# A change to a kernel

A Trainium2 kernel in Tile for eight cores. Each change is traced through the code before it is run; then its result is given, and at the end why.

## The inputs

From the reference program:

~~~python
kernel_name = 'mk_flamingo_gated_d1_seqx_r4_ba1ed9'
~~~

The reference program's inputs, by name, type and shape, before any split over the cores:

~~~text
x: bfloat16 [4, 512, 512]
fside_BxS2xS2_0: bfloat16 [4, 512, 512]
ctx_1024: bfloat16 [4, 512, 256]
g_xattn: bfloat16 [1]
g_ffn: bfloat16 [1]
L0_ffn_gate_w: bfloat16 [16, 512]
L0_ffn_gate_b: bfloat16 [16]
L0_ffn_w1_shared: bfloat16 [512, 352]
L0_ffn_w2_shared: bfloat16 [352, 512]
L0_ffn_w3_shared: bfloat16 [512, 352]
L0_ffn_w1_routed: bfloat16 [16, 512, 352]
L0_ffn_w2_routed: bfloat16 [16, 352, 512]
L0_ffn_w3_routed: bfloat16 [16, 512, 352]
~~~

## The kernel

This version passes the check below.

~~~python
from concourse import mybir
import concourse.bass as bass
from concourse.masks import make_identity
F32 = mybir.dt.float32
BF16 = mybir.dt.bfloat16
FP16 = mybir.dt.float16
I16 = mybir.dt.int16
I32 = mybir.dt.int32
ALU = mybir.AluOpType
ACTF = mybir.ActivationFunctionType
AX = mybir.AxisListType
EPSQ = 1e-6
QMAX = 127.0
RND = 1536.0
NRES = 11
def input_shard_spec():
    ab = ("core_a", "core_b")
    return {
        "x": (ab, None, None),
        "fside_BxS2xS2_0": (ab, None, None),
        "ctx_1024": (ab, None, None),
    }
def rsqrt_newton(nc, pool, x, shape, tag, iters=3):
    i = pool.tile(shape, I32, name=f"{tag}_i")
    y = pool.tile(shape, F32, name=f"{tag}_y")
    u = pool.tile(shape, F32, name=f"{tag}_u")
    nc.vector.tensor_scalar(i[:], x.bitcast(I32), 1, None, ALU.arith_shift_right)
    nc.vector.tensor_scalar(y[:].bitcast(I32), i[:], -1.0, 1597463007.0, ALU.mult, ALU.add)
    for _ in range(iters):
        nc.vector.scalar_tensor_tensor(u[:], y[:], -0.5, y[:], ALU.mult, ALU.mult)
        nc.vector.tensor_tensor(u[:], u[:], x, ALU.mult)
        nc.vector.scalar_tensor_tensor(y[:], u[:], 1.5, y[:], ALU.add, ALU.mult)
    return y
def kernel(tc, ins, outs):
    nc = tc.nc
    V, S, G, T, SP = nc.vector, nc.scalar, nc.gpsimd, nc.tensor, nc.sync
    out = outs[0]
    x, guw, dw = ins["x"], ins["fside_BxS2xS2_0"], ins["ctx_1024"]
    NE, H = 16, 352
    CH = [(0, 128), (128, 128), (256, 96)]
    half = nc.vector.partition_id() % 2
    with (
        tc.sbuf_pool(name="const", bufs=1) as cp,
        tc.sbuf_pool(name="wts", bufs=1) as wp,
        tc.sbuf_pool(name="keep", bufs=1) as kp,
    ):
        xb = kp.tile([128, 4, 512], BF16, name="xb")
        wg = kp.tile([128, 4, 512], BF16, name="wg")
        wd = kp.tile([128, 4, 256], BF16, name="wd")
        for h in range(2):
            SP.dma_start(xb[:, 2 * h:2 * h + 2, :], x[0, h * 256:(h + 1) * 256, :].rearrange("(p j) d -> p j d", j=2))
        S.dma_start(wg[:], guw[0].rearrange("(j p) d -> p j d", p=128))
        S.dma_start(wd[:], dw[0].rearrange("(j p) d -> p j d", p=128))
        gcol = cp.tile([128, 2], BF16, name="gcol")
        SP.dma_start(gcol[:, 0:1], ins["g_xattn"][None, :].to_broadcast([128, 1]))
        SP.dma_start(gcol[:, 1:2], ins["g_ffn"][None, :].to_broadcast([128, 1]))
        gwr = cp.tile([16, 512], BF16, name="gwr")
        SP.dma_start(gwr[:], ins["L0_ffn_gate_w"][:, :])
        gb = cp.tile([128, 16], BF16, name="gb")
        SP.dma_start(gb[:], ins["L0_ffn_gate_b"][None, :].to_broadcast([128, 16]))
        W1, W3, W2 = [], [], []
        def load_expert(pool, e):
            if e == 0:
                s1, s3, s2 = (ins[f"L0_ffn_w{i}_shared"][:, :] for i in (1, 3, 2))
            else:
                s1, s3, s2 = (ins[f"L0_ffn_w{i}_routed"][e - 1] for i in (1, 3, 2))
            w1 = pool.tile([128, 4, H], BF16, name=f"w1_{e}")
            w3 = pool.tile([128, 4, H], BF16, name=f"w3_{e}")
            w2 = pool.tile([128, 3, 512], BF16, name=f"w2_{e}")
            SP.dma_start(w1[:], s1.rearrange("(k p) h -> p k h", p=128))
            SP.dma_start(w3[:], s3.rearrange("(k p) h -> p k h", p=128))
            SP.dma_start(w2[:, 0:2, :], s2[0:256, :].rearrange("(k p) d -> p k d", p=128))
            SP.dma_start(w2[0:96, 2, :], s2[256:352, :])
            W1.append(w1)
            W3.append(w3)
            W2.append(w2)
        for e in range(NRES):
            load_expert(wp, e)
        idf = cp.tile([128, 128], F32, name="idf")
        make_identity(nc, idf[:])
        idb = cp.tile([128, 128], BF16, name="idb")
        idh = cp.tile([128, 128], FP16, name="idh")
        G.tensor_copy(idh[:], idf[:])
        G.tensor_copy(idb[:], idf[:])
        nrnd = cp.tile([128, 1], F32, name="nrnd")
        prnd = cp.tile([128, 1], F32, name="prnd")
        epsc = cp.tile([128, 1], F32, name="epsc")
        V.memset(nrnd[:], -RND)
        V.memset(prnd[:], RND)
        V.memset(epsc[:], 1e-5)
        tg = cp.tile([128, 2], F32, name="tg")
        x1 = kp.tile([128, 2, 512], F32, name="x1")
        x2T = kp.tile([128, 4, 256], BF16, name="x2T")
        probsT = kp.tile([16, 256], BF16, name="probsT")
        with (
            tc.sbuf_pool(name="s1", bufs=1) as sp,
            tc.psum_pool(name="p1", bufs=1) as pp,
        ):
            def small(n, name, dt=F32):
                return sp.tile([128, n], dt, name=name)
            st = sp.tile([128, 4, 6], F32, name="st")
            mv = sp.tile([128, 4, 2], F32, name="mv")
            sd, rs, nmr = small(4, "sd"), small(4, "rs"), small(4, "nmr")
            xn = sp.tile([128, 4, 512], FP16, name="xn")
            xa = sp.tile([128, 4, 512], FP16, name="xa")
            wa = sp.tile([128, 4, 512], BF16, name="wa")
            wda = sp.tile([128, 4, 256], BF16, name="wda")
            for h in range(2):
                hs = slice(2 * h, 2 * h + 2)
                for j in (2 * h, 2 * h + 1):
                    V.bn_stats(st[:, j, :], xb[:, j, :])
                    V.bn_aggr(mv[:, j, :], st[:, j, :])
                S.activation(sd[:, hs], mv[:, hs, 1], ACTF.Sqrt, bias=epsc[:])
                if h == 0:
                    S.activation(wa[:], wg[:], ACTF.Abs)
            wm2 = sp.tile([128, 2, 512], BF16, name="wm2")
            wm1 = sp.tile([128, 512], BF16, name="wm1")
            V.tensor_tensor(wm2[:], wa[:, 0:2, :], wa[:, 2:4, :], ALU.max)
            V.tensor_tensor(wm1[:], wm2[:, 0, :], wm2[:, 1, :], ALU.max)
            for h in range(2):
                hs = slice(2 * h, 2 * h + 2)
                V.reciprocal(rs[:, hs], sd[:, hs])
                if h == 1:
                    V.scalar_tensor_tensor(nmr[:, hs], mv[:, hs, 0], -1.0, rs[:, hs], ALU.mult, ALU.mult)
                for j in (2 * h, 2 * h + 1):
                    V.tensor_scalar(xn[:, j, :], xb[:, j, :], mv[:, j, 0:1], rs[:, j:j + 1], ALU.subtract, ALU.mult)
                    if h == 0:
                        V.tensor_scalar(xa[:, j, :].bitcast(I16), xn[:, j, :].bitcast(I16), 0x7FFF, None, ALU.bitwise_and)
                    else:
                        S.activation(xa[:, j, :], xb[:, j, :], ACTF.Abs, bias=nmr[:, j:j + 1], scale=rs[:, j:j + 1])
            S.activation(wda[:], wd[:], ACTF.Abs)
            def col_amax_T(m, c, ident, tag):
                ps = pp.tile([128, c, 128], m.dtype, name="ca", tag="ca", bufs=2)
                for k in range(c):
                    T.transpose(ps[:, k, :], m[:, k * 128:(k + 1) * 128], ident)
                am = small(c, f"{tag}_am")
                V.tensor_reduce(am[:], ps[:], axis=AX.X, op=ALU.max)
                return am
            def inv_floor(am, c, tag):
                V.tensor_scalar(am[:], am[:], EPSQ, None, ALU.max)
                iv = small(c, f"{tag}_iv")
                V.reciprocal(iv[:], am[:])
                return iv
            xm2 = sp.tile([128, 2, 512], FP16, name="xm2")
            xm1 = sp.tile([128, 512], FP16, name="xm1")
            V.tensor_tensor(xm2[:, 0, :], xa[:, 0, :], xa[:, 1, :], ALU.max)
            V.tensor_tensor(xm2[:, 1, :], xa[:, 2, :], xa[:, 3, :], ALU.max)
            V.tensor_tensor(xm1[:], xm2[:, 0, :], xm2[:, 1, :], ALU.max)
            dm2 = sp.tile([128, 2, 256], BF16, name="dm2")
            dm1 = sp.tile([128, 256], BF16, name="dm1")
            V.tensor_tensor(dm2[:], wda[:, 0:2, :], wda[:, 2:4, :], ALU.max)
            V.tensor_tensor(dm1[:], dm2[:, 0, :], dm2[:, 1, :], ALU.max)
            awg = col_amax_T(wm1, 4, idb[:], "wg")
            awgi = inv_floor(awg, 4, "wg")
            axx = col_amax_T(xm1, 4, idh[:], "xx")
            def bcast(col, c, tag):
                ps = pp.tile([128, c * 128], F32, name=f"bc_{tag}", tag="bc", bufs=2)
                for k in range(c):
                    T.transpose(ps[:, k * 128:(k + 1) * 128], col[:, k:k + 1].to_broadcast([128, 128]), idf[:])
                return ps
            r1, s0, s1_, y1_ = (small(4, f"q1_{i}") for i in range(4))
            V.scalar_tensor_tensor(r1[:], axx[:], EPSQ, awgi[:], ALU.max, ALU.mult)
            S.activation(s0[:], r1[:], ACTF.Sqrt)
            V.tensor_scalar(s1_[:], s0[:], EPSQ, None, ALU.max)
            V.reciprocal(y1_[:], s1_[:])
            sbp = bcast(s1_, 4, "s1")
            ybp = bcast(y1_, 4, "y1")
            sb = sp.tile([128, 512], F32, name="sb")
            yb = sp.tile([128, 512], F32, name="yb")
            S.copy(sb[:], sbp[:])
            S.copy(yb[:], ybp[:])
            S.activation(tg[:], gcol[:], ACTF.Tanh)
            awd = col_amax_T(dm1, 2, idb[:], "wd")
            awdi = inv_floor(awd, 2, "wd")
            def quant(j, n, src, srca, bsb, bps, mx, iv, dst, eng):
                c = n // 128
                scr = sp.tile([128, n], BF16, name="scr", tag="scr", bufs=2)
                V.tensor_tensor_reduce(scr[:], srca, bps, 1.0, 0.0, ALU.mult, ALU.max, accum_out=mx[:, j:j + 1])
                t = sp.tile([128, n], F32, name="t", tag="t", bufs=4)
                eng.tensor_tensor(t[:], src, bsb, ALU.mult)
                V.tensor_scalar(mx[:, j:j + 1], mx[:, j:j + 1], EPSQ, 1.0 / QMAX, ALU.max, ALU.mult)
                V.reciprocal(iv[:, j:j + 1], mx[:, j:j + 1])
                q = sp.tile([128, n], FP16, name="q", tag="q", bufs=3)
                S.activation(q[:], t[:], ACTF.Identity, bias=prnd[:], scale=iv[:, j:j + 1])
                V.tensor_scalar(q[:], q[:], RND + QMAX, RND - QMAX, ALU.min, ALU.max)
                ps = pp.tile([128, c, 128], FP16, name="qT", tag="qT", bufs=2)
                for k in range(c):
                    T.transpose(ps[:, k, :], q[:, k * 128:(k + 1) * 128], idh[:])
                S.activation(dst, ps[:], ACTF.Identity, bias=nrnd[:])
            wqT = sp.tile([128, 4, 512], BF16, name="wqT")
            xqT = sp.tile([128, 4, 512], BF16, name="xqT")
            wsc, wiv, xsc, xiv = (small(4, f"sc_{i}") for i in range(4))
            for j in range(4):
                quant(j, 512, wg[:, j, :], wa[:, j, :], sb[:], sbp[:], wsc, wiv, wqT[:, :, j * 128:(j + 1) * 128], G)
            for j in range(4):
                quant(j, 512, xn[:, j, :], xa[:, j, :], yb[:], ybp[:], xsc, xiv, xqT[:, :, j * 128:(j + 1) * 128], G)
            wscp = bcast(wsc, 4, "wsc")
            wscb = sp.tile([128, 512], F32, name="wscb")
            S.copy(wscb[:], wscp[:])
            a = sp.tile([128, 4, 256], F32, name="a")
            am = sp.tile([128, 256], F32, name="am")
            aa = sp.tile([128, 4, 256], F32, name="aa")
            for j in range(4):
                ph = pp.tile([128, 512], F32, name="ph", tag="ph", bufs=2)
                for k in range(4):
                    T.matmul(ph[:], xqT[:, k, j * 128:(j + 1) * 128], wqT[:, k, :], start=(k == 0), stop=(k == 3))
                hh = sp.tile([128, 512], F32, name="hh", bufs=2)
                V.tensor_tensor(hh[:], ph[:], wscb[:], ALU.mult)
                sg = sp.tile([128, 256], F32, name="sg", bufs=2)
                S.activation(sg[:], hh[:, 0:256], ACTF.Silu, scale=xsc[:, j:j + 1])
                V.scalar_tensor_tensor(a[:, j, :], hh[:, 256:512], xsc[:, j:j + 1], sg[:], ALU.mult, ALU.mult)
                S.activation(aa[:, j, :], a[:, j, :], ACTF.Abs)
                if j == 1:
                    V.tensor_tensor(am[:], aa[:, 0, :], aa[:, 1, :], ALU.max)
                elif j > 1:
                    V.tensor_tensor(am[:], aa[:, j, :], am[:], ALU.max)
            axa = col_amax_T(am, 2, idf[:], "xa")
            r2, s2_, y2_, hlf = (small(2, f"q2_{i}") for i in range(4))
            G.memset(hlf[:], 0.5)
            V.scalar_tensor_tensor(r2[:], axa[:], EPSQ, awdi[:], ALU.max, ALU.mult)
            G.tensor_tensor(s2_[:], r2[:], hlf[:], ALU.pow)
            V.tensor_scalar(s2_[:], s2_[:], EPSQ, None, ALU.max)
            V.reciprocal(y2_[:], s2_[:])
            s2p = bcast(s2_, 2, "s2")
            y2p = bcast(y2_, 2, "y2")
            sb2 = sp.tile([128, 256], F32, name="sb2")
            S.copy(sb2[:], s2p[:])
            dqT = sp.tile([128, 2, 512], BF16, name="dqT")
            aqT = sp.tile([128, 2, 256], BF16, name="aqT")
            dsc, div = small(4, "dsc"), small(4, "div")
            asc, aiv = small(2, "asc"), small(2, "aiv")
            ao = sp.tile([128, 2, 256], F32, name="ao")
            aoa = sp.tile([128, 2, 256], F32, name="aoa")
            V.tensor_copy(ao[:], a[:, bass.ds(half * 2, 2), :])
            V.tensor_copy(aoa[:], aa[:, bass.ds(half * 2, 2), :])
            for j in range(2):
                quant(j, 256, ao[:, j, :], aoa[:, j, :], y2p[:], y2p[:], asc, aiv, aqT[:, :, j * 128:(j + 1) * 128], V)
            for j in range(4):
                quant(j, 256, wd[:, j, :], wda[:, j, :], sb2[:], s2p[:], dsc, div, dqT[:, :, j * 128:(j + 1) * 128], G)
            dscp = bcast(dsc, 4, "dsc")
            dscb = sp.tile([128, 512], F32, name="dscb")
            S.copy(dscb[:], dscp[:])
            V.tensor_scalar(asc[:], asc[:], tg[:, 0:1], None, ALU.mult)
            x2 = sp.tile([128, 2, 512], F32, name="x2")
            st2 = sp.tile([128, 2, 6], F32, name="st2")
            mv2 = sp.tile([128, 2, 2], F32, name="mv2")
            rs2, ve2, nhlf = small(2, "rs2"), small(2, "ve2"), small(2, "nhlf")
            G.memset(nhlf[:], -0.5)
            for j in range(2):
                py = pp.tile([128, 512], F32, name="py", tag="ph", bufs=2)
                for k in range(2):
                    T.matmul(py[:], aqT[:, k, j * 128:(j + 1) * 128], dqT[:, k, :], start=(k == 0), stop=(k == 1))
                yy = sp.tile([128, 512], F32, name="yy", bufs=2)
                V.tensor_tensor(yy[:], py[:], dscb[:], ALU.mult)
                V.scalar_tensor_tensor(x1[:, j, :], yy[:], asc[:, j:j + 1], xb[:, bass.ds(half * 2 + j, 1), :].rearrange("p a d -> p (a d)"), ALU.mult, ALU.add)
                V.bn_stats(st2[:, j, :], x1[:, j, :])
                V.bn_aggr(mv2[:, j, :], st2[:, j, :])
            V.tensor_scalar(ve2[:], mv2[:, :, 1], 1e-5, None, ALU.add)
            G.tensor_tensor(rs2[:], ve2[:], nhlf[:], ALU.pow)
            for j in range(2):
                V.tensor_scalar(x2[:, j, :], x1[:, j, :], mv2[:, j, 0:1], rs2[:, j:j + 1], ALU.subtract, ALU.mult)
            x2Tf = sp.tile([128, 4, 256], F32, name="x2Tf")
            for k in range(4):
                ps = pp.tile([128, 256], F32, name="x2p", tag="qT", bufs=2)
                for j in range(2):
                    T.transpose(ps[:, j * 128:(j + 1) * 128], x2[:, j, k * 128:(k + 1) * 128], idf[:])
                S.copy(x2Tf[:, k, :], ps[:])
                G.tensor_copy(x2T[:, k, :], x2Tf[:, k, :])
            gwT = sp.tile([128, 4, 16], F32, name="gwT")
            pg = pp.tile([128, 4, 16], BF16, name="pg", tag="ca", bufs=2)
            for k in range(4):
                T.transpose(pg[:, k, :], gwr[:, k * 128:(k + 1) * 128], idb[0:16, 0:16])
            V.tensor_copy(gwT[:], pg[:])
            sc = sp.tile([128, 2, 16], F32, name="sc")
            sc2 = sp.tile([128, 2, 16], F32, name="sc2")
            gbf = sp.tile([128, 16], F32, name="gbf")
            V.tensor_copy(gbf[:], gb[:])
            t8 = sp.tile([128, 2, 8], F32, name="t8")
            ssum = sp.tile([128, 2], F32, name="ssum")
            probs = sp.tile([128, 2, 16], BF16, name="probs")
            ppT = pp.tile([16, 256], BF16, name="ppT", tag="bc", bufs=2)
            for j in range(2):
                pl = pp.tile([128, 16], F32, name="pl", tag="ph", bufs=2)
                for k in range(4):
                    T.matmul(pl[:], x2Tf[:, k, j * 128:(j + 1) * 128], gwT[:, k, :], start=(k == 0), stop=(k == 3))
                S.activation(sc[:, j, :], pl[:], ACTF.Tanh, scale=0.5)
                V.tensor_scalar(sc[:, j, :], sc[:, j, :], 0.5, 0.5, ALU.mult, ALU.add)
                V.tensor_tensor(sc[:, j, :], sc[:, j, :], gbf[:], ALU.add)
                V.max(t8[:, j, :], sc[:, j, :])
                V.memset(t8[:, j, 4:8], -3e38)
                V.match_replace(sc2[:, j, :], t8[:, j, :], sc[:, j, :], -3e38)
                V.tensor_tensor(sc2[:, j, :], sc2[:, j, :], sc[:, j, :], ALU.not_equal)
                V.tensor_tensor(sc2[:, j, :], sc2[:, j, :], sc[:, j, :], ALU.mult)
                V.tensor_reduce(ssum[:, j:j + 1], t8[:, j, 0:4], axis=AX.X, op=ALU.add)
                V.reciprocal(ssum[:, j:j + 1], ssum[:, j:j + 1])
                V.tensor_scalar(probs[:, j, :], sc2[:, j, :], ssum[:, j:j + 1], None, ALU.mult)
                T.transpose(ppT[:, j * 128:(j + 1) * 128], probs[:, j, :], idb[:])
            V.tensor_copy(probsT[:], ppT[:])
        sel = cp.tile([16, 16, 128], BF16, name="sel")
        V.tensor_copy(sel[:], idb[0:16, 0:16].unsqueeze(2).to_broadcast([16, 16, 128]))
        fin = kp.tile([128, 2, 512], BF16, name="fin")
        with (
            tc.sbuf_pool(name="wts2", bufs=1, reuse_waits="tile") as wp2,
            tc.sbuf_pool(name="m1", bufs=2) as mp,
            tc.psum_pool(name="pacc", bufs=1) as pa,
            tc.psum_pool(name="ph", bufs=1) as ph_,
        ):
            for e in range(NRES, NE + 1):
                load_expert(wp2, e)
            acc = [pa.tile([128, 512], F32, name=f"acc{j}") for j in range(2)]
            for e in range(NE + 1):
                h1 = ph_.tile([128, 4, 256], F32, name="h1")
                h3 = ph_.tile([128, 4, 256], F32, name="h3")
                for wt, hp in ((W1[e], h1), (W3[e], h3)):
                    for c, (o, m) in enumerate(CH):
                        for k in range(4):
                            T.matmul(hp[0:m, c, :], wt[:, k, o:o + m], x2T[:, k, :], start=(k == 0), stop=(k == 3))
                g = mp.tile([128, 3, 256], BF16, name="g")
                if e == 0:
                    for c, (o, m) in enumerate(CH):
                        sl = mp.tile([128, 256], F32, name="sl")
                        S.activation(sl[0:m], h1[0:m, c, :], ACTF.Silu)
                        V.tensor_tensor(g[0:m, c, :], h3[0:m, c, :], sl[0:m], ALU.mult)
                else:
                    pb = ph_.tile([128, 256], F32, name="pb")
                    T.matmul(pb[:], sel[:, e - 1, :], probsT[:], start=True, stop=True)
                    hc = mp.tile([128, 3, 256], F32, name="hc")
                    for c, (o, m) in enumerate(CH):
                        S.copy(hc[0:m, c, :], h1[0:m, c, :])
                        V.tensor_tensor(hc[0:m, c, :], h3[0:m, c, :], hc[0:m, c, :], ALU.mult)
                        S.activation(hc[0:m, c, :], hc[0:m, c, :], ACTF.Silu)
                        V.tensor_tensor(g[0:m, c, :], pb[0:m, :], hc[0:m, c, :], ALU.mult)
                for j in range(2):
                    for c, (o, m) in enumerate(CH):
                        T.matmul(acc[j][:], g[0:m, c, j * 128:(j + 1) * 128], W2[e][0:m, c, :],
                                 start=(e == 0 and c == 0), stop=(e == NE and c == 2))
            for j in range(2):
                V.scalar_tensor_tensor(fin[:, j, :], acc[j][:], tg[:, 1:2], x1[:, j, :], ALU.mult, ALU.add)
        every_pool = tc.sbuf_pool(name="evp", bufs=1)
        every = every_pool.__enter__().tile([128, 8, 2, 512], BF16, name="every")
        with tc.collective(replica_groups=[list(range(8))], shared_outs=[every[:]], sems=1) as cc:
            (recv,) = cc.sems
            cc.remote_dma_broadcast_einops(every[:], fin[:], remote_sem=recv, repeat="R p j d -> S p R j d")
            cc.wait_inc(recv, 16, acquire=[every[:]])
        SP.dma_start(out[:, :, :].flatten_outer_dims().rearrange("(r p j) d -> p r (j d)", r=8, j=2),
                     every[:].rearrange("p r j d -> p r (j d)"))
        every_pool.__exit__(None, None, None)
~~~

## The check

Each version is built for the chip and then run in the instruction-level simulator with its race detector on. The run must end, and the outputs must be finite and agree with the reference within bounds. A version can fail by a data race, a semaphore race, a deadlock, NaN or inf, wrong values, a read of memory that it has not written, or a refusal by the build. The simulator fills memory that was never written with NaN and refuses most reads of bytes that still belong to an earlier tile. Tile gives a tile its slot at its first write; tiles of one tag take their slots in the order in which the code first writes them, while other ready work may be reordered; a deadlock over slots is found when the kernel is built.

## Change 1, to the kernel above

~~~diff
--- before.py
+++ after.py
@@ -47,9 +47,9 @@
         xb = kp.tile([128, 4, 512], BF16, name="xb")
         wg = kp.tile([128, 4, 512], BF16, name="wg")
         wd = kp.tile([128, 4, 256], BF16, name="wd")
-        for h in range(2):
-            SP.dma_start(xb[:, 2 * h:2 * h + 2, :], x[0, h * 256:(h + 1) * 256, :].rearrange("(p j) d -> p j d", j=2))
-        S.dma_start(wg[:], guw[0].rearrange("(j p) d -> p j d", p=128))
+        for h, q in enumerate((SP, S)):
+            q.dma_start(xb[:, 2 * h:2 * h + 2, :], x[0, h * 256:(h + 1) * 256, :].rearrange("(p j) d -> p j d", j=2))
+        SP.dma_start(wg[:], guw[0].rearrange("(j p) d -> p j d", p=128))
         S.dma_start(wd[:], dw[0].rearrange("(j p) d -> p j d", p=128))
         gcol = cp.tile([128, 2], BF16, name="gcol")
         SP.dma_start(gcol[:, 0:1], ins["g_xattn"][None, :].to_broadcast([128, 1]))
@@ -82,14 +82,18 @@
         idh = cp.tile([128, 128], FP16, name="idh")
         G.tensor_copy(idh[:], idf[:])
         G.tensor_copy(idb[:], idf[:])
-        nrnd = cp.tile([128, 1], F32, name="nrnd")
-        prnd = cp.tile([128, 1], F32, name="prnd")
+        sel = cp.tile([16, 16, 128], BF16, name="sel")
+        G.tensor_copy(sel[:], idb[0:16, 0:16].unsqueeze(2).to_broadcast([16, 16, 128]))
+        hlf = cp.tile([128, 4], F32, name="hlf")
+        G.memset(hlf[:, 0:2], 0.5)
+        G.memset(hlf[:, 2:4], -0.5)
+        ones = cp.tile([128, 128], FP16, name="ones")
+        G.memset(ones[:], 1.0)
         epsc = cp.tile([128, 1], F32, name="epsc")
-        V.memset(nrnd[:], -RND)
-        V.memset(prnd[:], RND)
         V.memset(epsc[:], 1e-5)
         tg = cp.tile([128, 2], F32, name="tg")
         x1 = kp.tile([128, 2, 512], F32, name="x1")
+        x2 = kp.tile([128, 2, 512], BF16, name="x2")
         x2T = kp.tile([128, 4, 256], BF16, name="x2T")
         probsT = kp.tile([16, 256], BF16, name="probsT")
         with (
@@ -100,35 +104,35 @@
                 return sp.tile([128, n], dt, name=name)
             st = sp.tile([128, 4, 6], F32, name="st")
             mv = sp.tile([128, 4, 2], F32, name="mv")
-            sd, rs, nmr = small(4, "sd"), small(4, "rs"), small(4, "nmr")
+            sd, rs = small(4, "sd"), small(4, "rs")
             xn = sp.tile([128, 4, 512], FP16, name="xn")
             xa = sp.tile([128, 4, 512], FP16, name="xa")
             wa = sp.tile([128, 4, 512], BF16, name="wa")
             wda = sp.tile([128, 4, 256], BF16, name="wda")
+            xm2 = sp.tile([128, 2, 512], FP16, name="xm2")
+            xm1 = sp.tile([128, 512], FP16, name="xm1")
+            dum = small(1, "dum")
+            S.activation(dum[:], epsc[:], ACTF.Sqrt)
             for h in range(2):
                 hs = slice(2 * h, 2 * h + 2)
                 for j in (2 * h, 2 * h + 1):
                     V.bn_stats(st[:, j, :], xb[:, j, :])
+                for j in (2 * h, 2 * h + 1):
                     V.bn_aggr(mv[:, j, :], st[:, j, :])
                 S.activation(sd[:, hs], mv[:, hs, 1], ACTF.Sqrt, bias=epsc[:])
-                if h == 0:
-                    S.activation(wa[:], wg[:], ACTF.Abs)
+                V.reciprocal(rs[:, hs], sd[:, hs])
+                for j in (2 * h, 2 * h + 1):
+                    V.tensor_scalar(xn[:, j, :], xb[:, j, :], mv[:, j, 0:1], rs[:, j:j + 1], ALU.subtract, ALU.mult)
+                V.tensor_scalar(xa[:, hs, :].bitcast(I16), xn[:, hs, :].bitcast(I16), 0x7FFF, None, ALU.bitwise_and)
+                V.tensor_tensor(xm2[:, h, :], xa[:, 2 * h, :], xa[:, 2 * h + 1, :], ALU.max)
+            V.tensor_tensor(xm1[:], xm2[:, 0, :], xm2[:, 1, :], ALU.max)
+            for j in range(4):
+                S.activation(wa[:, j, :], wg[:, j, :], ACTF.Abs)
+            S.activation(wda[:], wd[:], ACTF.Abs)
             wm2 = sp.tile([128, 2, 512], BF16, name="wm2")
             wm1 = sp.tile([128, 512], BF16, name="wm1")
             V.tensor_tensor(wm2[:], wa[:, 0:2, :], wa[:, 2:4, :], ALU.max)
             V.tensor_tensor(wm1[:], wm2[:, 0, :], wm2[:, 1, :], ALU.max)
-            for h in range(2):
-                hs = slice(2 * h, 2 * h + 2)
-                V.reciprocal(rs[:, hs], sd[:, hs])
-                if h == 1:
-                    V.scalar_tensor_tensor(nmr[:, hs], mv[:, hs, 0], -1.0, rs[:, hs], ALU.mult, ALU.mult)
-                for j in (2 * h, 2 * h + 1):
-                    V.tensor_scalar(xn[:, j, :], xb[:, j, :], mv[:, j, 0:1], rs[:, j:j + 1], ALU.subtract, ALU.mult)
-                    if h == 0:
-                        V.tensor_scalar(xa[:, j, :].bitcast(I16), xn[:, j, :].bitcast(I16), 0x7FFF, None, ALU.bitwise_and)
-                    else:
-                        S.activation(xa[:, j, :], xb[:, j, :], ACTF.Abs, bias=nmr[:, j:j + 1], scale=rs[:, j:j + 1])
-            S.activation(wda[:], wd[:], ACTF.Abs)
             def col_amax_T(m, c, ident, tag):
                 ps = pp.tile([128, c, 128], m.dtype, name="ca", tag="ca", bufs=2)
                 for k in range(c):
@@ -141,15 +145,6 @@
                 iv = small(c, f"{tag}_iv")
                 V.reciprocal(iv[:], am[:])
                 return iv
-            xm2 = sp.tile([128, 2, 512], FP16, name="xm2")
-            xm1 = sp.tile([128, 512], FP16, name="xm1")
-            V.tensor_tensor(xm2[:, 0, :], xa[:, 0, :], xa[:, 1, :], ALU.max)
-            V.tensor_tensor(xm2[:, 1, :], xa[:, 2, :], xa[:, 3, :], ALU.max)
-            V.tensor_tensor(xm1[:], xm2[:, 0, :], xm2[:, 1, :], ALU.max)
-            dm2 = sp.tile([128, 2, 256], BF16, name="dm2")
-            dm1 = sp.tile([128, 256], BF16, name="dm1")
-            V.tensor_tensor(dm2[:], wda[:, 0:2, :], wda[:, 2:4, :], ALU.max)
-            V.tensor_tensor(dm1[:], dm2[:, 0, :], dm2[:, 1, :], ALU.max)
             awg = col_amax_T(wm1, 4, idb[:], "wg")
             awgi = inv_floor(awg, 4, "wg")
             axx = col_amax_T(xm1, 4, idh[:], "xx")
@@ -162,41 +157,68 @@
             V.scalar_tensor_tensor(r1[:], axx[:], EPSQ, awgi[:], ALU.max, ALU.mult)
             S.activation(s0[:], r1[:], ACTF.Sqrt)
             V.tensor_scalar(s1_[:], s0[:], EPSQ, None, ALU.max)
+            sbp = bcast(s1_, 4, "s1")
             V.reciprocal(y1_[:], s1_[:])
-            sbp = bcast(s1_, 4, "s1")
             ybp = bcast(y1_, 4, "y1")
             sb = sp.tile([128, 512], F32, name="sb")
             yb = sp.tile([128, 512], F32, name="yb")
             S.copy(sb[:], sbp[:])
             S.copy(yb[:], ybp[:])
-            S.activation(tg[:], gcol[:], ACTF.Tanh)
-            awd = col_amax_T(dm1, 2, idb[:], "wd")
-            awdi = inv_floor(awd, 2, "wd")
-            def quant(j, n, src, srca, bsb, bps, mx, iv, dst, eng):
+            zc = small(1, "zc")
+            V.tensor_scalar(zc[:], s0[:, 0:1], 0.0, None, ALU.min)
+            S.activation(tg[:], gcol[:], ACTF.Tanh, bias=zc[:])
+            def quant(js, n, src, srca, bsb, bps, mx, iv, dst, by_pool, tag):
                 c = n // 128
-                scr = sp.tile([128, n], BF16, name="scr", tag="scr", bufs=2)
-                V.tensor_tensor_reduce(scr[:], srca, bps, 1.0, 0.0, ALU.mult, ALU.max, accum_out=mx[:, j:j + 1])
-                t = sp.tile([128, n], F32, name="t", tag="t", bufs=4)
-                eng.tensor_tensor(t[:], src, bsb, ALU.mult)
-                V.tensor_scalar(mx[:, j:j + 1], mx[:, j:j + 1], EPSQ, 1.0 / QMAX, ALU.max, ALU.mult)
-                V.reciprocal(iv[:, j:j + 1], mx[:, j:j + 1])
-                q = sp.tile([128, n], FP16, name="q", tag="q", bufs=3)
-                S.activation(q[:], t[:], ACTF.Identity, bias=prnd[:], scale=iv[:, j:j + 1])
-                V.tensor_scalar(q[:], q[:], RND + QMAX, RND - QMAX, ALU.min, ALU.max)
-                ps = pp.tile([128, c, 128], FP16, name="qT", tag="qT", bufs=2)
-                for k in range(c):
-                    T.transpose(ps[:, k, :], q[:, k * 128:(k + 1) * 128], idh[:])
-                S.activation(dst, ps[:], ACTF.Identity, bias=nrnd[:])
+                m = len(js)
+                lo, hi = js[0], js[-1] + 1
+                for j in js:
+                    scr = sp.tile([128, n], BF16, name="scr", tag="scr", bufs=2)
+                    V.tensor_tensor_reduce(scr[:], srca[:, j, :], bps, 1.0, 0.0, ALU.mult, ALU.max, accum_out=mx[:, j:j + 1])
+                V.tensor_scalar(mx[:, lo:hi], mx[:, lo:hi], EPSQ, 1.0 / QMAX, ALU.max, ALU.mult)
+                V.reciprocal(iv[:, lo:hi], mx[:, lo:hi])
+                qi = sp.tile([128, m, n], I16, name="qi", tag="qi", bufs=2)
+                q = sp.tile([128, m, n], BF16, name="q", tag="q", bufs=2)
+                for i, j in enumerate(js):
+                    if j in by_pool:
+                        t = sp.tile([128, n], F32, name="t", tag="t", bufs=4)
+                        G.tensor_tensor(t[:], src[:, j, :], bsb, ALU.mult)
+                        S.mul(qi[:, i, :], t[:], iv[:, j:j + 1])
+                    else:
+                        V.scalar_tensor_tensor(qi[:, i, :], src[:, j, :], iv[:, j:j + 1], bps, ALU.mult, ALU.mult)
+                V.tensor_scalar(q[:], qi[:], QMAX, -QMAX, ALU.min, ALU.max)
+                ps = pp.tile([128, c, m * 128], BF16, name="qT", tag="qT", bufs=2)
+                for i in range(m):
+                    for k in range(c):
+                        T.transpose(ps[:, k, i * 128:(i + 1) * 128], q[:, i, k * 128:(k + 1) * 128], idb[:])
+                S.copy(dst, ps[:])
             wqT = sp.tile([128, 4, 512], BF16, name="wqT")
             xqT = sp.tile([128, 4, 512], BF16, name="xqT")
             wsc, wiv, xsc, xiv = (small(4, f"sc_{i}") for i in range(4))
-            for j in range(4):
-                quant(j, 512, wg[:, j, :], wa[:, j, :], sb[:], sbp[:], wsc, wiv, wqT[:, :, j * 128:(j + 1) * 128], G)
-            for j in range(4):
-                quant(j, 512, xn[:, j, :], xa[:, j, :], yb[:], ybp[:], xsc, xiv, xqT[:, :, j * 128:(j + 1) * 128], G)
+            for js in ((0, 1), (2, 3)):
+                quant(js, 512, wg, wa, sb[:], sbp[:], wsc, wiv, wqT[:, :, js[0] * 128:(js[1] + 1) * 128], (1, 2, 3), "w")
+            for js in ((0, 1), (2, 3)):
+                quant(js, 512, xn, xa, yb[:], ybp[:], xsc, xiv, xqT[:, :, js[0] * 128:(js[1] + 1) * 128], (1, 3), "x")
             wscp = bcast(wsc, 4, "wsc")
             wscb = sp.tile([128, 512], F32, name="wscb")
             S.copy(wscb[:], wscp[:])
+            dm2 = sp.tile([128, 2, 256], BF16, name="dm2")
+            dm1 = sp.tile([128, 256], BF16, name="dm1")
+            V.tensor_tensor(dm2[:], wda[:, 0:2, :], wda[:, 2:4, :], ALU.max)
+            V.tensor_tensor(dm1[:], dm2[:, 0, :], dm2[:, 1, :], ALU.max)
+            awd = col_amax_T(dm1, 2, idb[:], "wd")
+            awdi = inv_floor(awd, 2, "wd")
+            gwT = sp.tile([128, 4, 16], FP16, name="gwT")
+            pg = pp.tile([128, 4, 16], BF16, name="pg", tag="ca", bufs=2)
+            for k in range(4):
+                T.transpose(pg[:, k, :], gwr[:, k * 128:(k + 1) * 128], idb[0:16, 0:16])
+            V.tensor_copy(gwT[:], pg[:])
+            psg = pp.tile([128, 16], F32, name="psg", tag="ca", bufs=2)
+            for k in range(4):
+                T.matmul(psg[:], ones[:], gwT[:, k, :], start=(k == 0), stop=(k == 3))
+            gsum = small(16, "gsum")
+            V.tensor_copy(gsum[:], psg[:])
+            gb5 = sp.tile([128, 2, 16], F32, name="gb5")
+            V.tensor_scalar(gb5[:], gb[:].unsqueeze(1).to_broadcast([128, 2, 16]), 0.5, None, ALU.add)
             a = sp.tile([128, 4, 256], F32, name="a")
             am = sp.tile([128, 256], F32, name="am")
             aa = sp.tile([128, 4, 256], F32, name="aa")
@@ -215,13 +237,12 @@
                 elif j > 1:
                     V.tensor_tensor(am[:], aa[:, j, :], am[:], ALU.max)
             axa = col_amax_T(am, 2, idf[:], "xa")
-            r2, s2_, y2_, hlf = (small(2, f"q2_{i}") for i in range(4))
-            G.memset(hlf[:], 0.5)
+            r2, s2_, y2_ = (small(2, f"q2_{i}") for i in range(3))
             V.scalar_tensor_tensor(r2[:], axa[:], EPSQ, awdi[:], ALU.max, ALU.mult)
-            G.tensor_tensor(s2_[:], r2[:], hlf[:], ALU.pow)
+            G.tensor_tensor(s2_[:], r2[:], hlf[:, 0:2], ALU.pow)
             V.tensor_scalar(s2_[:], s2_[:], EPSQ, None, ALU.max)
+            s2p = bcast(s2_, 2, "s2")
             V.reciprocal(y2_[:], s2_[:])
-            s2p = bcast(s2_, 2, "s2")
             y2p = bcast(y2_, 2, "y2")
             sb2 = sp.tile([128, 256], F32, name="sb2")
             S.copy(sb2[:], s2p[:])
@@ -233,71 +254,74 @@
             aoa = sp.tile([128, 2, 256], F32, name="aoa")
             V.tensor_copy(ao[:], a[:, bass.ds(half * 2, 2), :])
             V.tensor_copy(aoa[:], aa[:, bass.ds(half * 2, 2), :])
-            for j in range(2):
-                quant(j, 256, ao[:, j, :], aoa[:, j, :], y2p[:], y2p[:], asc, aiv, aqT[:, :, j * 128:(j + 1) * 128], V)
-            for j in range(4):
-                quant(j, 256, wd[:, j, :], wda[:, j, :], sb2[:], s2p[:], dsc, div, dqT[:, :, j * 128:(j + 1) * 128], G)
+            quant((0, 1), 256, wd, wda, sb2[:], s2p[:], dsc, div, dqT[:, :, 0:256], (1,), "d")
+            quant((2, 3), 256, wd, wda, sb2[:], s2p[:], dsc, div, dqT[:, :, 256:512], (2, 3), "d")
+            quant((0, 1), 256, ao, aoa, None, y2p[:], asc, aiv, aqT[:], (), "a")
             dscp = bcast(dsc, 4, "dsc")
             dscb = sp.tile([128, 512], F32, name="dscb")
             S.copy(dscb[:], dscp[:])
             V.tensor_scalar(asc[:], asc[:], tg[:, 0:1], None, ALU.mult)
-            x2 = sp.tile([128, 2, 512], F32, name="x2")
             st2 = sp.tile([128, 2, 6], F32, name="st2")
             mv2 = sp.tile([128, 2, 2], F32, name="mv2")
-            rs2, ve2, nhlf = small(2, "rs2"), small(2, "ve2"), small(2, "nhlf")
-            G.memset(nhlf[:], -0.5)
+            rs2, ve2, hrs, nm2 = small(2, "rs2"), small(2, "ve2"), small(2, "hrs"), small(2, "nm2")
+            lg = sp.tile([128, 2, 16], F32, name="lg")
+            sc = sp.tile([128, 2, 16], F32, name="sc")
+            pls = []
             for j in range(2):
                 py = pp.tile([128, 512], F32, name="py", tag="ph", bufs=2)
                 for k in range(2):
                     T.matmul(py[:], aqT[:, k, j * 128:(j + 1) * 128], dqT[:, k, :], start=(k == 0), stop=(k == 1))
                 yy = sp.tile([128, 512], F32, name="yy", bufs=2)
-                V.tensor_tensor(yy[:], py[:], dscb[:], ALU.mult)
-                V.scalar_tensor_tensor(x1[:, j, :], yy[:], asc[:, j:j + 1], xb[:, bass.ds(half * 2 + j, 1), :].rearrange("p a d -> p (a d)"), ALU.mult, ALU.add)
+                V.scalar_tensor_tensor(yy[:], py[:], asc[:, j:j + 1], dscb[:], ALU.mult, ALU.mult)
+                V.tensor_tensor(x1[:, j, :], yy[:], xb[:, bass.ds(half * 2 + j, 1), :].rearrange("p a d -> p (a d)"), ALU.add)
+                tp = pp.tile([128, 4, 128], F32, name="x1T", tag="qT", bufs=2)
+                for k in range(4):
+                    T.transpose(tp[:, k, :], x1[:, j, k * 128:(k + 1) * 128], idf[:])
+                hi = sp.tile([128, 4, 128], FP16, name="hi", bufs=2)
+                lo = sp.tile([128, 4, 128], FP16, name="lo", bufs=2)
+                S.copy(hi[:], tp[:])
                 V.bn_stats(st2[:, j, :], x1[:, j, :])
+                V.tensor_tensor(lo[:], tp[:], hi[:], ALU.subtract)
                 V.bn_aggr(mv2[:, j, :], st2[:, j, :])
+                pl = pp.tile([128, 16], F32, name="pl", tag="ca", bufs=2)
+                for k in range(4):
+                    T.matmul(pl[:], hi[:, k, :], gwT[:, k, :], start=(k == 0), stop=False)
+                for k in range(4):
+                    T.matmul(pl[:], lo[:, k, :], gwT[:, k, :], start=False, stop=(k == 3))
+                pls.append(pl)
             V.tensor_scalar(ve2[:], mv2[:, :, 1], 1e-5, None, ALU.add)
-            G.tensor_tensor(rs2[:], ve2[:], nhlf[:], ALU.pow)
+            G.tensor_tensor(rs2[:], ve2[:], hlf[:, 2:4], ALU.pow)
+            V.tensor_scalar(nm2[:], mv2[:, :, 0], -1.0, None, ALU.mult)
+            V.tensor_scalar(hrs[:], rs2[:], 0.5, None, ALU.mult)
+            for j in range(2):
+                V.scalar_tensor_tensor(lg[:, j, :], gsum[:], nm2[:, j:j + 1], pls[j][:], ALU.mult, ALU.add)
+                S.activation(sc[:, j, :], lg[:, j, :], ACTF.Tanh, scale=hrs[:, j:j + 1])
+            sc2 = sp.tile([128, 2, 16], F32, name="sc2")
+            t8 = sp.tile([128, 2, 8], F32, name="t8")
+            ssum = small(2, "ssum")
+            probs = sp.tile([128, 2, 16], BF16, name="probs")
+            V.scalar_tensor_tensor(sc[:], sc[:], 0.5, gb5[:], ALU.mult, ALU.add)
+            for j in range(2):
+                V.max(t8[:, j, :], sc[:, j, :])
+            V.memset(t8[:, :, 4:8], -3e38)
+            for j in range(2):
+                V.match_replace(sc2[:, j, :], t8[:, j, :], sc[:, j, :], -3e38)
+            V.tensor_reduce(ssum[:], t8[:, :, 0:4], axis=AX.X, op=ALU.add)
+            V.tensor_tensor(sc2[:], sc2[:], sc[:], ALU.not_equal)
+            V.reciprocal(ssum[:], ssum[:])
+            V.tensor_tensor(sc2[:], sc2[:], sc[:], ALU.mult)
             for j in range(2):
                 V.tensor_scalar(x2[:, j, :], x1[:, j, :], mv2[:, j, 0:1], rs2[:, j:j + 1], ALU.subtract, ALU.mult)
-            x2Tf = sp.tile([128, 4, 256], F32, name="x2Tf")
-            for k in range(4):
-                ps = pp.tile([128, 256], F32, name="x2p", tag="qT", bufs=2)
-                for j in range(2):
-                    T.transpose(ps[:, j * 128:(j + 1) * 128], x2[:, j, k * 128:(k + 1) * 128], idf[:])
-                S.copy(x2Tf[:, k, :], ps[:])
-                G.tensor_copy(x2T[:, k, :], x2Tf[:, k, :])
-            gwT = sp.tile([128, 4, 16], F32, name="gwT")
-            pg = pp.tile([128, 4, 16], BF16, name="pg", tag="ca", bufs=2)
-            for k in range(4):
-                T.transpose(pg[:, k, :], gwr[:, k * 128:(k + 1) * 128], idb[0:16, 0:16])
-            V.tensor_copy(gwT[:], pg[:])
-            sc = sp.tile([128, 2, 16], F32, name="sc")
-            sc2 = sp.tile([128, 2, 16], F32, name="sc2")
-            gbf = sp.tile([128, 16], F32, name="gbf")
-            V.tensor_copy(gbf[:], gb[:])
-            t8 = sp.tile([128, 2, 8], F32, name="t8")
-            ssum = sp.tile([128, 2], F32, name="ssum")
-            probs = sp.tile([128, 2, 16], BF16, name="probs")
             ppT = pp.tile([16, 256], BF16, name="ppT", tag="bc", bufs=2)
             for j in range(2):
-                pl = pp.tile([128, 16], F32, name="pl", tag="ph", bufs=2)
-                for k in range(4):
-                    T.matmul(pl[:], x2Tf[:, k, j * 128:(j + 1) * 128], gwT[:, k, :], start=(k == 0), stop=(k == 3))
-                S.activation(sc[:, j, :], pl[:], ACTF.Tanh, scale=0.5)
-                V.tensor_scalar(sc[:, j, :], sc[:, j, :], 0.5, 0.5, ALU.mult, ALU.add)
-                V.tensor_tensor(sc[:, j, :], sc[:, j, :], gbf[:], ALU.add)
-                V.max(t8[:, j, :], sc[:, j, :])
-                V.memset(t8[:, j, 4:8], -3e38)
-                V.match_replace(sc2[:, j, :], t8[:, j, :], sc[:, j, :], -3e38)
-                V.tensor_tensor(sc2[:, j, :], sc2[:, j, :], sc[:, j, :], ALU.not_equal)
-                V.tensor_tensor(sc2[:, j, :], sc2[:, j, :], sc[:, j, :], ALU.mult)
-                V.tensor_reduce(ssum[:, j:j + 1], t8[:, j, 0:4], axis=AX.X, op=ALU.add)
-                V.reciprocal(ssum[:, j:j + 1], ssum[:, j:j + 1])
                 V.tensor_scalar(probs[:, j, :], sc2[:, j, :], ssum[:, j:j + 1], None, ALU.mult)
                 T.transpose(ppT[:, j * 128:(j + 1) * 128], probs[:, j, :], idb[:])
             V.tensor_copy(probsT[:], ppT[:])
-        sel = cp.tile([16, 16, 128], BF16, name="sel")
-        V.tensor_copy(sel[:], idb[0:16, 0:16].unsqueeze(2).to_broadcast([16, 16, 128]))
+            for j in range(2):
+                ps = pp.tile([128, 4, 128], BF16, name="x2p", tag="qT", bufs=2)
+                for k in range(4):
+                    T.transpose(ps[:, k, :], x2[:, j, k * 128:(k + 1) * 128], idb[:])
+                S.copy(x2T[:, :, j * 128:(j + 1) * 128], ps[:])
         fin = kp.tile([128, 2, 512], BF16, name="fin")
         with (
             tc.sbuf_pool(name="wts2", bufs=1, reuse_waits="tile") as wp2,
~~~

### Trace

1. Hunks, in order.
   - The `x` loads split over SP and S; `wg` moves to SP.
   - `nrnd`/`prnd` go. `sel` is built early on G; `ones` is new, `hlf` is now [128,4] and `x2` is now BF16 in pool `keep`.
   - Statistics, `xn`, `xa`, `xm2` merge into one loop; `dum` is new.
   - `sbp` is issued before `y1_`; `zc` biases the Tanh.
   - `quant` handles pairs, with I16 `qi`, BF16 `q`, and a `qT` tile of [128,c,256].
   - `dm1`/`awd` move down; `gwT` moves up and becomes FP16; `psg`, `gsum`, `gb5` are new.
   - `r2`'s power uses `hlf`; `quant` for `wd` precedes `ao`.
   - The gate becomes an FP16 hi/lo split of transposed `x1`; top-4 is batched; `x2T` comes from BF16 transposes.

2. Loads. `enumerate((SP, S))` gives h=0 to `xb[:,0:2]` and h=1 to `xb[:,2:4]`, rows 0–255 and 256–511. Every plane has one writer, and Tile supplies the completion waits. The later `bass.ds(half*2+j,1)` reads hit the same planes as before.

3. Early constants. `sel` reads `idb[0:16,0:16]` after `G.tensor_copy(idb...)`. Reader and writer are both Pool, and that order alone is not enough across Q7 cores, but Tile tracks the tile dependency. `hlf[:,0:2]`=0.5 and `hlf[:,2:4]`=-0.5 match their two readers, both two columns wide.

4. Statistics loop, h=0: planes 0,1 go bn_stats, bn_aggr, `sd[:,0:2]`, `rs[:,0:2]`, `xn`, `xa[:,0:2]`, `xm2[:,0]`. For h=1: planes 2,3 and `xm2[:,1]`. Then `xm1`. Does dropping `nmr` lose anything? Masking with 0x7FFF clears the FP16 sign, so `xa`=|xn| in both halves. `wa` is written plane by plane before `wm2` reads it. `dum` is written and never read, from an `epsc` already set.

5. `zc` = min(s0,0). `s0` is a square root of a positive product, so `zc`=0 and `tg` is unchanged.

6. `quant`, first trip js=(0,1), n=512, c=4, m=2. `wsc[:,0:1]` and `[:,1:2]` get maxima, then columns 0:2 are scaled and inverted into `wiv`. i=0: j=0 is not in (1,2,3), so V writes `qi[:,0]` from `wg`, `wiv` and `sbp`; one tensor input is PSUM, which the Trainium skill's PSUM page permits. i=1: G multiplies SBUF `wg` and `sb`, and S writes `qi[:,1]`. No Pool operand is in PSUM. Second trip: js=(2,3), both by Pool. All planes of `qi` are written before the clamp. Last call: js=(0,1), `by_pool=()`, so `bsb=None` is never used.

7. `ps` is 4×256×2 = 2048 bytes, exactly a bank. Transposes write [:,k,0:128] and [:,k,128:256] with BF16 in and out, an even unit-step run. `dst` is [128,4,256], and [128,2,256] for c=2. Shapes agree.

8. Rounding: was the old +1536 FP16 trick doing what the I16 store now does? The stored value is the product at about ±127, and the clamp keeps ±127, exact in BF16. The Trainium skill does not state the rounding of a float to int16 store. Nearest rounding would equal the old result up to ties; this remains a residual risk.

9. PSUM slots: `ca`, `bc`, `ph`, `qT` at two each make 8 banks. `ca` order: wg, xx, wd, pg, psg, xa, pl0, pl1. `pls` keeps both last ones, and nothing follows them. `bc`: s1, y1, wsc, s2, y2, dsc, ppT. wsc needs s1 free (after the `wg` quant); s2 needs y1 free; y2 needs wsc copied; dsc needs s2p free, whose last readers are the `wd` quants, ahead in the code; ppT needs y2p free after the `ao` quant. `qT`: seven quant tiles, two `x1T` (2048 bytes), two `x2p`. No cycle.

10. Gate. `psg` = ones^T·gwT summed over k = column sums of the gate weights on all 128 rows. `pl` = x1·gw by eight matmuls, start only at the first, stop at the last. Each `pl` has its own bank, so pl1's clear cannot touch pl0. `lg` = pl − mean·gsum, and Tanh scale `hrs` = 0.5·rs: equal to the old 0.5·logit. `hi`+`lo` keeps about 22 bits, and BF16 weights fit FP16 apart from tiny values. `lo` reads PSUM `tp` and SBUF `hi`; S and V share that bank but Tile serializes them.

11. Top-4. `t8` is fully written by max, columns 4:8 overwritten, then match_replace; sum over 0:4 gives [128,2]. `sc` = 0.5·tanh + (gb+0.5), as before. `x1` = py·asc·dscb + xb, the same product reordered. `x2T`: `x2p[:,k,:]` goes to columns j·128, all 256 filled.

12. Space, bytes per partition during `s1`. wts 11×8704=95744. keep without `fin`: 18944. const about 6560. s1: large tiles 88704 plus smalls about 1888 = 90592. Sum 211840, against 208 KiB = 212992. `fin` (2048) is first written after `s1` closes. If a pool reserved it from the start, the sum would be 213888, 896 over. With a slot given at first write, `fin` need not be there, and the skill's 208 KiB is itself approximate. The margin is thin, yet the printed rule closes on the fitting side.

13. Weighing. No certain fault was found. The riskiest new access is the I16 `qi` store, with all its planes written before `V.tensor_scalar(q[:], qi[:], QMAX, -QMAX, ...)`; the second risk is SBUF space, a refusal by the build. The forecast is a pass, with those two doubts.

Verdict before the run: it passes the check (chance of passing: 70 in 100).

### Result

The version was refused by the build.

~~~text
ValueError: Not enough space for pool "s1" with 88.46875 kb per partition, max_allocated=0 in MemoryType.SB. There was 87.4375 kb per partition left
Pool allocated at kernel.py:117
~~~

## Trying a fix

Pool "s1" asks for 88.46875 KiB, 90592 bytes per partition, and 87.4375 KiB, 89536 bytes, are left: 1056 too few. Step 12 has that request right but leaves `fin` out. With its 2048 bytes, the trace's total is already 896 over, so `keep` is likely reserved whole at the start; the other 160 bytes are not accounted for by printed lines. The change adds 2048 bytes to `keep` with `x2` and 256 to `const` with `ones`. In `s1`, `qi` and `q` take 2 x 2048 each, 8192 together, where the old `q` took 3072. A repair must free at least 1056 bytes. Tag "t" holds four buffers of 2048, while no pair sends more than two planes through it. Three buffers free 2048 and leave every value and both `qi` and `q` pairs as they are.

~~~diff
--- before.py
+++ after.py
@@ -181,5 +181,5 @@
                 for i, j in enumerate(js):
                     if j in by_pool:
-                        t = sp.tile([128, n], F32, name="t", tag="t", bufs=4)
+                        t = sp.tile([128, n], F32, name="t", tag="t", bufs=3)
                         G.tensor_tensor(t[:], src[:, j, :], bsb, ALU.mult)
                         S.mul(qi[:, i, :], t[:], iv[:, j:j + 1])
~~~

Pool "s1" falls to 88544 bytes, 992 below the 89536 left. The later `wts2` and `m1` need about 52224 and 11264 bytes once `s1` has closed, so they fit. Each `t` is read only by its own `S.mul`, whose other needs come earlier in the code, so three slots should close no cycle. What the refusal may have hidden is the rounding of the int16 store and the gate's hi/lo precision; both look sound, and a pass is more likely. Chance of passing: 79 in 100.

The patched version passed the check.

The run confirms that 2048 bytes less in `s1` are enough and that the refusal hid no second fault the check can see; the patched version was not run on a chip. The patch cures the fault for the check. It gives up the fourth `t` buffer, so Pool can run one product less ahead of `S.mul`; `bufs=1` for `qi` or for `q` would free the same 2048 bytes.

## Why change 1 failed

The rule is that a pool's size counts each of its tags (its `bufs` times its largest tile), whenever its tiles are first written; the exact reservation of `keep` rests on the sum, not on a printed line. Besides `x2` and `ones`, change 1 added `hlf` (32) to the outer pools and removed `nrnd` and `prnd` (64), a net 2272 bytes. Before it, likely 91808 bytes were left, enough even for the new `s1`.

On a chip. The build refuses this version, so no program exists and nothing reaches a chip.

The trace in hindsight. Step 12 had the deciding sum with `fin` in it and then dismissed it: "With a slot given at first write, `fin` need not be there". That rule says when a tile takes its slot; it does not say that a pool's size leaves out tiles written later. `fin = kp.tile([128, 2, 512], BF16, name="fin")` belongs to `keep`, which is open around `s1`, and each of its names has space of its own.

The step also called the margin thin and closed on the fitting side, although the sum without `fin` had only 1152 bytes to spare against a limit it called approximate. Comparing with the passing kernel would have helped: `x2` had moved from `s1` to `keep`, and `hlf` and `ones` had joined `const`.

The int16 rounding doubt of step 8 stands in the patched version as well, which met the bounds.

To carry over. When a change moves or adds tiles in a long-lived pool, add up every tag of that pool (its `bufs` times its largest tile), those first written after the inner pool closes included, before judging whether the inner pool fits. A sum that close to the limit does not support a pass while it leaves out a tile of an open pool.
